# A change to a kernel

A Trainium2 kernel in raw Bass. Each change is traced through the code before it is run; then its result is given, and at the end why.

## The inputs

From the reference program:

~~~python
kernel_name = 'mk_conv_seq_d4_conv_nhwc256_r2_38a86e'
~~~

The reference program's inputs, by name, type and shape:

~~~text
x: float32 [64, 32, 32, 128]
L0_conv_w1: float32 [256, 256]
L0_conv_b1: float32 [256]
L0_conv_w2: float32 [256]
L0_conv_b2: float32 []
L0_conv_w_y: float32 [128]
L1_conv_Wq: float32 [128, 16]
L1_conv_bq: float32 [16]
L1_conv_Wk: float32 [128, 16]
L1_conv_bk: float32 [16]
L1_conv_Wv: float32 [128, 128]
L1_conv_bv: float32 [128]
L1_conv_gamma: float32 []
L2_conv_wq: float32 [128, 16]
L2_conv_bq: float32 [16]
L2_conv_wk: float32 [128, 16]
L2_conv_bk: float32 [16]
L2_conv_wv: float32 [128, 128]
L2_conv_bv: float32 [128]
L3_conv_w1: float32 [256, 256]
L3_conv_b1: float32 [256]
L3_conv_w2: float32 [256]
L3_conv_b2: float32 []
L3_conv_w_y: float32 [128]
~~~

## The kernel

This version passes the check below. Parts that the changes do not touch are left out, as marked.

~~~python
import math
from contextlib import ExitStack
import numpy as np
import concourse.bass as bass
from concourse import mybir
F32 = mybir.dt.float32
F32R = mybir.dt.float32r
ALU = mybir.AluOpType
ACT = mybir.ActivationFunctionType
AX_X = mybir.AxisListType.X
P = 128
SIDE = 32
CELLS = SIDE * SIDE
BATCH = 64
HID = 256
DQK = 16
BANK = 512
# ... lines 18 to 34 left out
            visit(r, y, left)
    return path
LATE, OLD, NEW, STEP, EDGE = range(5)
# ... lines 38 to 44 stand in the diff
    for n, (r, y, x) in enumerate(path):
        earlier = [level[c] for c in neighbours(y, x) if rank[c] < n]
        level[y, x] = max(earlier, default=-1 if (y, x) != (0, 0) else 0) + 1
# ... lines 48 to 60 stand in the diff
        def run(kind, key, n, a, b):
            if ops[kind] and ops[kind][-1][0] == key:
                _, n0, k, a0, b0 = ops[kind][-1]
                follows = all((s is None) == (s0 is None) and (s is None or s == s0 + k)
                              for s, s0 in ((a, a0), (b, b0)))
                if n == n0 + k and follows:
                    ops[kind][-1] = (key, n0, k + 1, a0, b0)
                    return
# ... lines 69 to 82 stand in the diff
            by_turn.setdefault((kind, t), []).append((n, a, b))
            for a, kind, t in terms[2:]:
                by_turn.setdefault((kind, t), []).append((n, None, a))
            if len(near) < 4:
                by_turn.setdefault((EDGE, len(near)), []).append((n, None, None))
            for t, d in enumerate(new, 4 - len(new)):
                by_turn.setdefault((STEP, (t, 4 / len(near))), []).append((n, None, members[lv - 1].index(d)))
        for (kind, turn), terms in sorted(by_turn.items()):
            for n, a, b in terms:
                run(kind, turn, n, a, b)
        for kind, out in ((LATE, sums_late), (OLD, sums_old), (NEW, sums_new)):
# ... lines 94 to 115 stand in the diff
IMAGES = 32
GROUPS = BATCH // IMAGES
HALVES = HID // P
WIDE = max(level_size(lv) for lv in range(LEVELS))
NC = ENDING + 1
LAYERS = 2
JOBS = LAYERS * BATCH
MT = CELLS // P
UNITS = 2 * MT
DEEP = 4
PROBS = 4
ROW_GROUP = P // 2
ROW_GROUPS = [slice(0, ROW_GROUP), slice(ROW_GROUP, P)]
COPIES = 3
# ... lines 130 to 151 stand in the diff
    return 0 <= i < JOBS
def job_layer(i):
    return i // IMAGES % LAYERS
def job_image(i):
    return i // (LAYERS * IMAGES) * IMAGES + i % IMAGES
def half(h):
    return slice(h * BANK, (h + 1) * BANK)
def tile(m):
    return slice(m * P, (m + 1) * P)
def network(nc, ctx, t):
    sb = lambda name, shape, dt=F32: ctx.enter_context(nc.sbuf_tensor(name, shape, dt))
    sem = lambda name: ctx.enter_context(nc.semaphore(name))
    psum = [ctx.enter_context(nc.psum_tensor(f"psum{n}", [P, CELLS], F32)) for n in range(4)]
    inner = [nc.dram_tensor(f"layer{n}_out", [BATCH, P, CELLS], F32, kind="Internal").ap() for n in range(3)]
    scan_in = [t["x_cells"], inner[2]]
    scan_out = [inner[0], t["y_cells"]]
# ... lines 168 to 176 stand in the diff
    w2_col = [sb(f"w2_col{n}", [P, HALVES]) for n in range(2)]
    w2wy = [[sb(f"w2wy{n}_{h}", [P, P]) for h in range(HALVES)] for n in range(2)]
    wy_col = [sb(f"wy_col{n}", [P, 1]) for n in range(2)]
    b2wy = [sb(f"b2wy{n}", [P, 1]) for n in range(2)]
# ... lines 181 to 188 stand in the diff
    shrink = [sb(f"shrink{n}", [P, MT]) for n in range(2)]
    ratio, excess, square, slope, bend, log_sum = (sb(n, [P, MT]) for n in
                                                   ("ratio", "excess", "square", "slope", "bend", "log_sum"))
    shift = [sb(f"shift{n}", [P, 2, STRIP], F32R) for n in range(2)]
    wq_rows = [sb(f"wq_rows{n}", [P, P]) for n in range(LAYERS)]
    wk_rows = [sb(f"wk_rows{n}", [P, ROW_GROUP]) for n in range(LAYERS)]
# ... lines 195 to 198 left out
    bk_rows = [sb(f"bk_rows{n}", [P, 1]) for n in range(LAYERS)]
    wv_sb = [sb(f"wv{n}", [P, P]) for n in range(LAYERS)]
    bv_col = [sb(f"bv_col{n}", [P, 1]) for n in range(LAYERS)]
    gamma_col = sb("gamma_col", [P, 1])
    ident = sb("ident", [P, P])
# ... lines 204 to 217 stand in the diff
    out_stored = [sem(f"out_stored{n}") for n in range(DEEP)]
    k_raw, k_high, k_ready = sem("k_raw"), sem("k_high"), sem("k_ready")
    q_raw, q_high, q_ready = sem("q_raw"), sem("q_high"), sem("q_ready")
    v_raw, v_ready = sem("v_raw"), sem("v_ready")
    rows_ready, row_max, row_summed = sem("rows_ready"), sem("row_max"), sem("row_summed")
    guess_ready, shrink_ready, log_turn, shift_ready = (sem(n) for n in
                                                        ("guess_ready", "shrink_ready", "log_turn", "shift_ready"))
    shift_rows, shift_placed = sem("shift_rows"), sem("shift_placed")
    keys_ready, probs_ready, mixed, out_ready = (sem(n) for n in ("keys_ready", "probs_ready", "mixed", "out_ready"))
    block = ctx.enter_context(nc.Block())
    HEADS_CLEARED = 4 * LAYERS + 4
    HEADS_IN = 16 * ((6 + 3 + 6 + 6 + 2) * LAYERS + 1)
    HEADS_READY = 18
# ... lines 231 to 249 stand in the diff
            sp.dma_start(w1_sum[n][:], w1[P:2 * P, :]).then_inc(scan_weights_in[n], 16)
            sp.dma_start(b1_col[n][:], b1.rearrange("(h p) -> p h", p=P)).then_inc(scan_weights_in[n], 16)
            sp.dma_start(w2_col[n][:], w2.rearrange("(h p) -> p h", p=P)).then_inc(scan_weights_in[n], 16)
            for h in range(HALVES):
                sp.dma_start(w2wy[n][h][:], w_y.rearrange("(a c) -> a c", a=1).to_broadcast([P, P])
                             ).then_inc(scan_weights_in[n], 16)
            sp.dma_start(wy_col[n][:], w_y.rearrange("(c a) -> c a", a=1)).then_inc(scan_weights_in[n], 16)
            sp.dma_start(b2wy[n][:], b2.to_broadcast([P, 1])).then_inc(scan_weights_in[n], 16)
        def load_heads():
            sp.wait_ge(heads_cleared, HEADS_CLEARED)
            for n, (wq, bq, wk, bk, wv, bv) in enumerate(heads):
                for g in range(COPIES):
                    rows = slice(DQK * g, DQK * (g + 1))
                    sp.dma_start(wk_rows[n][:, rows], wk).then_inc(heads_in, 16)
                    for first in (0, ROW_GROUP):
                        rows = slice(first + DQK * g, first + DQK * (g + 1))
                        sp.dma_start(wq_rows[n][:, rows], wq).then_inc(heads_in, 16)
                        sp.dma_start(bq_rows[n][rows, :], bq.rearrange("(d a) -> d a", a=1)).then_inc(heads_in, 16)
                        sp.dma_start(bk_rows[n][rows, :], bk.rearrange("(d a) -> d a", a=1)).then_inc(heads_in, 16)
                sp.dma_start(wv_sb[n][:], wv).then_inc(heads_in, 16)
                sp.dma_start(bv_col[n][:], bv.rearrange("(c a) -> c a", a=1)).then_inc(heads_in, 16)
            sp.dma_start(gamma_col[:], t["L1_conv_gamma"].to_broadcast([P, 1])).then_inc(heads_in, 16)
        def load_image(i):
            if not is_job(i):
                return
            if i >= DEEP:
                sp.wait_ge(out_stored[i % DEEP], 16 * (i // DEEP))
            if job_layer(i) > 0:
# ... lines 278 to 327 stand in the diff
            nc.gpsimd.memset(wq_rows[n][:], 0.0).then_inc(heads_cleared, 1)
            nc.gpsimd.memset(wk_rows[n][:], 0.0).then_inc(heads_cleared, 1)
            nc.gpsimd.memset(bq_rows[n][:], 0.0).then_inc(heads_cleared, 1)
            nc.gpsimd.memset(bk_rows[n][:], 0.0).then_inc(heads_cleared, 1)
        for n in range(2):
            nc.gpsimd.memset(shift[n][:].bitcast(F32), 0.0).then_inc(heads_cleared, 1)
        nc.gpsimd.memset(ident[:], 0.0).then_inc(heads_cleared, 1)
# ... lines 335 to 353 stand in the diff
            s, y, e = total[i % 2], guess[i % 2], shrink[i % 2]
            first, second = (shift[i % 2][:, :, r + TOP_ROW:r + TOP_ROW + MT].rearrange("p h (m a) -> p h m a", a=2)
                             for r in (0, ROW_GROUP))
            value = ratio[:].rearrange("p (h m) -> p h m", h=2)
            turn = LOG_TURNS * i
            pool.wait_ge(shrink_ready, i + 1)
            nc.gpsimd.tensor_tensor(ratio[:], e[:], s[:], ALU.mult).then_inc(log_turn, 1)
            pool.wait_ge(log_turn, turn + 1)
            nc.gpsimd.tensor_scalar(excess[:], ratio[:], -1.0, None, ALU.add).then_inc(log_turn, 1)
            pool.wait_ge(log_turn, turn + 2)
            nc.gpsimd.tensor_tensor(square[:], excess[:], excess[:], ALU.mult).then_inc(log_turn, 1)
            nc.gpsimd.tensor_scalar(slope[:], excess[:], 1.0 / 3.0, -0.5, ALU.mult, ALU.add).then_inc(log_turn, 1)
            pool.wait_ge(log_turn, turn + 4)
            nc.gpsimd.tensor_scalar(bend[:], square[:], -0.25, None, ALU.mult).then_inc(log_turn, 1)
            pool.wait_ge(log_turn, turn + 5)
            nc.gpsimd.tensor_tensor(slope[:], slope[:], bend[:], ALU.add).then_inc(log_turn, 1)
            pool.wait_ge(log_turn, turn + 6)
            nc.gpsimd.tensor_tensor(slope[:], slope[:], square[:], ALU.mult).then_inc(log_turn, 1)
            pool.wait_ge(log_turn, turn + 7)
            nc.gpsimd.tensor_tensor(log_sum[:], slope[:], excess[:], ALU.add).then_inc(log_turn, 1)
            pool.wait_ge(log_turn, turn + 8)
            nc.gpsimd.tensor_tensor(log_sum[:], log_sum[:], y[:], ALU.add).then_inc(log_turn, 1)
            pool.wait_ge(log_turn, turn + 9)
            nc.gpsimd.tensor_tensor(ratio[:], top[i % 2][:], log_sum[:], ALU.subtract).then_inc(log_turn, 1)
            pool.wait_ge(log_turn, turn + 10)
            positive(pool, shift_rows, 2 * (i - 1))
            nc.gpsimd.tensor_copy(first[:, :, :, 0], value).then_inc(log_turn, 1)
            nc.gpsimd.tensor_copy(second[:, :, :, 0], value).then_inc(log_turn, 1)
            pool.wait_ge(log_turn, turn + 12)
            nc.gpsimd.tensor_tensor(first[:, :, :, 1], value, first[:, :, :, 0], ALU.subtract
# ... lines 384 to 397 stand in the diff
            dve.wait_ge(scan_weights_in[n], 16 * 8)
            nc.vector.tensor_scalar(w1_sum[n][:], w1_sum[n][:], 0.25, None, ALU.mult).then_inc(scan_weights_ready, 1)
            nc.vector.tensor_tensor(b2wy[n][:], b2wy[n][:], wy_col[n][:], ALU.mult).then_inc(scan_weights_ready, 1)
            for h in range(HALVES):
                nc.vector.tensor_scalar(w2wy[n][h][:], w2wy[n][h][:], w2_col[n][:, h:h + 1], None,
                                        ALU.mult).then_inc(scan_weights_ready, 1)
            dve.wait_ge(scan_weights_ready, (n + 1) * (2 + HALVES))
        def prepare_heads():
            dve.wait_ge(heads_in, HEADS_IN)
            nc.vector.tensor_copy(ident_r[:], ident[:]).then_inc(heads_ready, 1)
            nc.vector.tensor_tensor(bv_col[0][:], bv_col[0][:], gamma_col[:], ALU.mult).then_inc(heads_ready, 1)
            nc.vector.tensor_scalar(wv_sb[0][:], wv_sb[0][:], gamma_col[:], None, ALU.mult).then_inc(heads_ready, 1)
            turn = 3
            for a, g in LOW_COPY.items():
                first = slice(DQK * g, DQK * (g + 1))
                second = slice(ROW_GROUP + DQK * g, ROW_GROUP + DQK * (g + 1))
                nc.vector.tensor_reduce(low_rows[a][:], ident[:, first], AX_X, ALU.add).then_inc(heads_ready, 1)
                nc.vector.tensor_reduce(other_rows[:], ident[:, second], AX_X, ALU.add).then_inc(heads_ready, 1)
                turn += 2
                dve.wait_ge(heads_ready, turn)
# ... lines 418 to 420 left out
                dve.wait_ge(heads_ready, turn)
            nc.vector.tensor_reduce(top_ones[:], ident[:, TOP_ROW:TOP_ROW + 2], AX_X, ALU.add
                                    ).then_inc(heads_ready, 1)
            nc.vector.tensor_reduce(other_rows[:], ident[:, ROW_GROUP + TOP_ROW:ROW_GROUP + TOP_ROW + 2], AX_X,
                                    ALU.add).then_inc(heads_ready, 1)
            turn += 2
            dve.wait_ge(heads_ready, turn)
            nc.vector.tensor_tensor(top_ones[:], top_ones[:], other_rows[:], ALU.add).then_inc(heads_ready, 1)
            turn += 1
            dve.wait_ge(heads_ready, turn)
            for n in range(LAYERS):
                nc.vector.tensor_tensor(low_bias["k"][n][:], low_rows["k"][:], bk_rows[n][:], ALU.mult
                                        ).then_inc(heads_ready, 1)
                nc.vector.tensor_tensor(low_bias["q"][n][:], low_rows["q"][:], bq_rows[n][:], ALU.mult
                                        ).then_inc(heads_ready, 1)
                turn += 2
                dve.wait_ge(heads_ready, turn)
# ... lines 438 to 494 stand in the diff
                    positive(dve, shift_ready, i - 1)
                dve.wait_ge(rows_ready, MT * i + m + 1)
                nc.vector.reduce_max(top[i % 2][:, m:m + 1], rows_ps[m % 2][:], AX_X, negate=True
                                     ).then_inc(row_max, 1)
        def split_keys(i):
            if is_job(i):
# ... lines 501 to 505 left out
                nc.vector.scalar_tensor_tensor(k[i % 3][:], misc_ps, bk_rows[n][:], k[i % 3][:],
                                               ALU.add, ALU.subtract).then_inc(k_ready, 1)
        def split_queries(i, h):
            if is_job(i):
                n = job_layer(i)
                dve.wait_ge(q_raw, 2 * i + h + 1)
                nc.vector.tensor_scalar(q[i % 3][:, half(h)], misc_ps, low_rows["q"][:], low_bias["q"][n][:],
                                        ALU.mult, ALU.add).then_inc(q_high, 1)
                dve.wait_ge(q_high, 2 * i + h + 1)
                nc.vector.scalar_tensor_tensor(q[i % 3][:, half(h)], misc_ps, bq_rows[n][:], q[i % 3][:, half(h)],
                                               ALU.add, ALU.subtract).then_inc(q_ready, 1)
# ... lines 517 to 521 left out
        def guess_log(i):
            if is_job(i):
                dve.wait_ge(row_summed, MT * (i + 1))
                nc.vector.tensor_scalar(guess[i % 2][:], total[i % 2][:].bitcast(mybir.dt.int32), LN2 / 2.0**23,
                                        -(127.0 - 0.043) * LN2, ALU.mult, ALU.add).then_inc(guess_ready, 1)
        def output(i, h):
            if is_job(i):
                dve.wait_ge(mixed, UNITS * i + MT * (h + 1))
                nc.vector.scalar_tensor_tensor(x[i % DEEP][:, half(h)], mix_ps, bv_col[job_layer(i)][:],
                                               x[i % DEEP][:, half(h)], ALU.add, ALU.add).then_inc(out_ready, 1)
        def attention(j, s):
# ... lines 533 to 543 left out
            if s == 7:
                place_shift(j + 1, 0)
# ... lines 546 to 572 stand in the diff
                nc.scalar.activation(rows_ps[m % 2][:], rows_ps[m % 2][:], ACT.Exp, bias=top[i % 2][:, m:m + 1],
                                     accum_out=total[i % 2][:, m:m + 1]).then_inc(row_summed, 1)
        def values(i, h):
            if is_job(i):
                act.wait_ge(v_raw, 2 * i + h + 1)
                nc.scalar.activation(v[i % 2][:, half(h)], misc_ps, ACT.Copy).then_inc(v_ready, 1)
        def shrink_sums(i):
            if is_job(i):
                act.wait_ge(guess_ready, i + 1)
                nc.scalar.activation(shrink[i % 2][:], guess[i % 2][:], ACT.Exp, scale=-1.0).then_inc(shrink_ready, 1)
        def attention(j, s):
# ... lines 584 to 586 left out
            if s == 5:
                shrink_sums(j + 1)
# ... lines 589 to 637 stand in the diff
            h, n = u // MT, u % MT
            g, m = n % 2, n // 2
            if n == 0:
                pe.wait_ge(shift_placed, 2 * i + h + 1)
            positive(pe, probs_ready, UNITS * i + u - 1)
            nc.tensor.matmul(keys_ps[g], k[i % 3][ROW_GROUPS[g], tile(m)], q[i % 3][ROW_GROUPS[g], half(h)],
                             start=True, stop=True).then_inc(keys_ready, 1)
        def row_energies(i, m):
# ... lines 646 to 653 left out
            for g in range(2):
                mm = nc.tensor.matmul(rows_ps[m % 2][:, half(g)], q[i % 3][ROW_GROUPS[g], tile(m)],
                                      k[i % 3][ROW_GROUPS[g], :], start=True, stop=True)
            mm.then_inc(rows_ready, 1)
        def mix(i, u):
# ... lines 659 to 661 left out
            pe.wait_ge(probs_ready, UNITS * i + u + 1)
            if u == 0:
                pe.wait_ge(v_ready, 2 * i + 2)
# ... lines 665 to 671 stand in the diff
                return
            pe.wait_ge(x_in[i % DEEP], 16 * (i // DEEP + 1))
            positive(pe, q_ready, 2 * i)
            positive(pe, shift_placed, 2 * (i - 1))
            for g in range(2):
                mm = nc.tensor.matmul(misc_ps[ROW_GROUPS[g], :], wk_rows[job_layer(i)][:], x[i % DEEP][:, half(g)],
                                      start=True, stop=True)
            mm.then_inc(k_raw, 1)
# ... lines 680 to 688 left out
        def project_values(i, h):
            if not is_job(i):
                return
            if h == 0:
                pe.wait_ge(q_ready, 2 * min(i + 2, JOBS))
# ... lines 694 to 696 left out
            for m in range(MT // 2):
                mm = nc.tensor.matmul(misc_ps[:, tile(m)], x[i % DEEP][:, tile(h * MT // 2 + m)],
                                      wv_sb[job_layer(i)][:], start=True, stop=True)
            mm.then_inc(v_raw, 1)
        def spread_shift(i, h):
# ... lines 702 to 709 left out
            for m in range(MT // 2):
                mm = nc.tensor.matmul(misc_ps[:, tile(m)], shift[i % 2][:, h, 2 * m:2 * m + P], ident_r[:],
                                      start=True, stop=True)
            mm.then_inc(shift_rows, 1)
        def attention(j, s):
# ... lines 715 to 725 left out
            if s == 7:
                spread_shift(j + 1, 0)
# ... lines 728 to 744 stand in the diff
def kernel(**inputs):
    import concourse.bacc as bacc
    from concourse.bass_utils import run_bass_kernel_spmd
    arrays = {n: np.asarray(a) for n, a in inputs.items()}
    x = arrays.pop("x").reshape(BATCH, CELLS, P)[:, GRID, :]
# ... lines 750 to 754 left out
    t["y_cells"] = nc.dram_tensor("y_cells", [BATCH, P, CELLS], F32, kind="ExternalOutput").ap()
# ... lines 756 to 760 left out
~~~

## The check

Each version is built for the chip and then run in the instruction-level simulator with its race detector on. The run must end, and the outputs must be finite and agree with the reference within bounds. A version can fail by a data race, a semaphore race, a deadlock, NaN or inf, wrong values, a read of memory that it has not written, or a refusal by the build. The simulator fills memory that was never written with NaN and refuses most reads of bytes that still belong to an earlier tile.

## Change 1, to the kernel above

~~~diff
--- before.py
+++ after.py
@@ -38,7 +38,7 @@
 def neighbours(y, x):
     near = ((y - 1, x), (y + 1, x), (y, x - 1), (y, x + 1))
     return [(a, b) for a, b in near if 0 <= a < SIDE and 0 <= b < SIDE]
-def wavefront():
+def levels_of_cells():
     path = spiral_path()
     rank = {(y, x): n for n, (_, y, x) in enumerate(path)}
     level, ring = {}, {}
@@ -48,13 +48,48 @@
         ring[y, x] = r
     ending = {path[n][1:] for n in range(1, CELLS) if n + 1 == CELLS or path[n + 1][0] != path[n][0]}
     order = sorted(level, key=lambda c: (c in ending, level[c], ring[c]))
-    at = {c: n for n, c in enumerate(order)}
-    levels = max(level.values()) + 1
-    members = [[c for c in order if level[c] == lv] for lv in range(levels)]
-    starts = [sum(len([c for c in m if c not in ending]) for m in members[:lv]) for lv in range(levels + 1)]
-    ends = [next((at[c] for c in m if c in ending), None) for m in members]
+    return rank, level, ending, order
+RANK, LEVEL, ENDING_CELLS, ORDER = levels_of_cells()
+LEVELS = max(LEVEL.values()) + 1
+STARTS = [sum(LEVEL[c] < lv and c not in ENDING_CELLS for c in ORDER) for lv in range(LEVELS + 1)]
+OWN_LEVEL = [LEVEL[c] for c in ORDER]
+CHUNK = 96
+WINDOW = 5 * CHUNK
+def chunk_levels():
+    first = [0, 2]
+    for lv in range(2, LEVELS):
+        if STARTS[lv + 1] - STARTS[first[-1]] > CHUNK and lv > first[-1]:
+            first.append(lv)
+    return first + [LEVELS]
+CHUNKS = chunk_levels()
+ENDING = len(CHUNKS) - 1
+def chunk_cells(k):
+    return slice(STARTS[-1], CELLS) if k == ENDING else slice(STARTS[CHUNKS[k]], STARTS[CHUNKS[k + 1]])
+def chunk_size(k):
+    return chunk_cells(k).stop - chunk_cells(k).start
+def chunk_places():
+    places, cursor = {ENDING: 0, 0: chunk_size(ENDING)}, 0
+    kept = chunk_size(ENDING) + chunk_size(0)
+    for k in range(1, ENDING):
+        if cursor + chunk_size(k) > WINDOW:
+            cursor = 0
+        places[k] = kept + cursor
+        cursor += chunk_size(k)
+    return places, kept + WINDOW
+PLACES, ARENA = chunk_places()
+PLACE = [PLACES[k] + n for k in range(ENDING + 1) for n in range(chunk_size(k))]
+def chunk_places_of(k):
+    return slice(PLACES[k], PLACES[k] + chunk_size(k))
+def earlier_tenants(k):
+    mine = range(PLACES[k], PLACES[k] + chunk_size(k))
+    return [e for e in range(1, k) if k < ENDING and set(mine) & set(range(PLACES[e], PLACES[e] + chunk_size(e)))]
+def wavefront():
+    at = {c: PLACE[n] for n, c in enumerate(ORDER)}
+    position = {c: n for n, c in enumerate(ORDER)}
+    members = [[c for c in ORDER if LEVEL[c] == lv] for lv in range(LEVELS)]
+    ends = [next((at[c] for c in m if c in ENDING_CELLS), None) for m in members]
     sums_late, sums_old, sums_new, steps, edges = [], [], [], [], []
-    first_read, last_read = [level[c] for c in order], [level[c] for c in order]
+    first_read, last_read = list(OWN_LEVEL), list(OWN_LEVEL)
     for lv, cells in enumerate(members):
         ops = {kind: [] for kind in (LATE, OLD, NEW, STEP, EDGE)}
         by_turn = {}
@@ -69,14 +104,14 @@
             ops[kind].append((key, n, 1, a, b))
         for n, c in enumerate(cells):
             near = neighbours(*c)
-            late = sorted((d for d in near if rank[d] > rank[c]), key=rank.get, reverse=True)
-            early = sorted((d for d in near if rank[d] < rank[c]), key=rank.get)
-            old = [d for d in early if level[d] < lv - 1]
-            new = [d for d in early if level[d] == lv - 1]
-            assert all(level[d] > lv for d in late) and len(late + old) > 0 and len(late + old + new) == len(near)
+            late = sorted((d for d in near if RANK[d] > RANK[c]), key=RANK.get, reverse=True)
+            early = sorted((d for d in near if RANK[d] < RANK[c]), key=RANK.get)
+            old = [d for d in early if LEVEL[d] < lv - 1]
+            new = [d for d in early if LEVEL[d] == lv - 1]
+            assert all(LEVEL[d] > lv for d in late) and len(late + old) > 0 and len(late + old + new) == len(near)
             for d in near:
-                first_read[at[d]] = min(first_read[at[d]], lv)
-                last_read[at[d]] = max(last_read[at[d]], lv)
+                first_read[position[d]] = min(first_read[position[d]], lv)
+                last_read[position[d]] = max(last_read[position[d]], lv)
             terms = ([(at[d], LATE, t) for t, d in enumerate(late)] + [(at[d], OLD, t) for t, d in enumerate(old)]
                      + [(at[d], NEW, t) for t, d in enumerate(new, 4 - len(new))])
             (a, _, _), (b, kind, t) = terms[:2]
@@ -94,22 +129,11 @@
             out.append([o[1:] for o in ops[kind]])
         steps.append([(n, k, b, factor) for (_, factor), n, k, _, b in ops[STEP]])
         edges.append([(n, k, count) for count, n, k, _, _ in ops[EDGE]])
-    grid = np.array([y * SIDE + x for y, x in order])
-    return grid, starts, ends, sums_late, sums_old, sums_new, steps, edges, first_read, last_read
-GRID, STARTS, ENDS, SUMS_LATE, SUMS_OLD, SUMS_NEW, STEPS, EDGES, FIRST_READ, LAST_READ = wavefront()
-LEVELS = len(STARTS) - 1
-def chunk_levels():
-    first = [0, 2]
-    for lv in range(2, LEVELS):
-        if STARTS[lv + 1] - STARTS[first[-1]] > CELLS // 8 and lv > first[-1]:
-            first.append(lv)
-    return first + [LEVELS]
-CHUNKS = chunk_levels()
-ENDING = len(CHUNKS) - 1
+    grid = np.array([y * SIDE + x for y, x in ORDER])
+    return grid, ends, sums_late, sums_old, sums_new, steps, edges, first_read, last_read
+GRID, ENDS, SUMS_LATE, SUMS_OLD, SUMS_NEW, STEPS, EDGES, FIRST_READ, LAST_READ = wavefront()
 def level_size(lv):
     return STARTS[lv + 1] - STARTS[lv] + (ENDS[lv] is not None)
-def chunk_cells(k):
-    return slice(STARTS[-1], CELLS) if k == ENDING else slice(STARTS[CHUNKS[k]], STARTS[CHUNKS[k + 1]])
 def positive(engine, semaphore, value):
     if not isinstance(value, int) or value > 0:
         engine.wait_ge(semaphore, value)
@@ -130,22 +154,35 @@
 LOW_COPY = {"q": 0, "k": 1}
 TOP_ROW = 54
 STRIP = P + MT
+EARLY = JOBS - 12
 LN2 = math.log(2.0)
-OWN_LEVEL = [lv for lv in range(LEVELS) for _ in range(STARTS[lv], STARTS[lv + 1])]
-OWN_LEVEL += [lv for lv in range(LEVELS) if ENDS[lv] is not None]
-def late_count(lv):
-    return sum(len(SUMS_LATE[v]) for v in range(lv))
-def turn_count(lv):
-    return sum(len(kind[v]) for kind in (SUMS_OLD, SUMS_NEW, EDGES, STEPS) for v in range(lv))
-LATE_ROUND, TURN_ROUND = late_count(LEVELS), turn_count(LEVELS)
+JOIN = 64
+A, B, BOTH = range(3)
+STREAMS = (A, B, BOTH)
+SPAN = {A: range(JOIN), B: range(JOIN), BOTH: range(JOIN, LEVELS)}
+PICTURES = {A: slice(0, IMAGES), B: slice(IMAGES, BATCH), BOTH: slice(0, BATCH)}
+def count(c):
+    return PICTURES[c].stop - PICTURES[c].start
+def levels_done(n, c, lv):
+    return n * len(SPAN[c]) + lv + 1 - SPAN[c].start
+def late_count(n, c, lv):
+    per = [len(SUMS_LATE[v]) for v in SPAN[c]]
+    return n * sum(per) + sum(per[:lv - SPAN[c].start])
+def step_turns(c, lv):
+    return len(STEPS[lv]) * (2 if (c, lv) == (BOTH, JOIN) else 1)
+def turn_count(n, c, lv):
+    per = [len(SUMS_OLD[v]) + len(SUMS_NEW[v]) + len(EDGES[v]) + step_turns(c, v) for v in SPAN[c]]
+    return n * sum(per) + sum(per[:lv - SPAN[c].start])
+def streams_at(lv):
+    return (A, B) if lv < JOIN else (BOTH,)
 def own_parts(lv):
     n = STARTS[lv + 1] - STARTS[lv]
-    return [(0, n, STARTS[lv])] * (n > 0) + ([(n, 1, ENDS[lv])] if ENDS[lv] is not None else [])
-def columns(t, lv, o=0, k=None):
-    n = level_size(lv)
-    return t[:, 0:IMAGES * n].rearrange("p (b n) -> p b n", b=IMAGES)[:, :, o:o + (n if k is None else k)]
-def cells(t, lv):
-    return t[:, :, 0:level_size(lv)]
+    return [(0, n, PLACE[STARTS[lv]])] * (n > 0) + ([(n, 1, ENDS[lv])] if ENDS[lv] is not None else [])
+def columns(t, c, lv, o=0, k=None):
+    n, b = level_size(lv), count(c)
+    return t[:, 0:b * n].rearrange("p (b n) -> p b n", b=b)[:, :, o:o + (n if k is None else k)]
+def cells(t, c, lv):
+    return t[:, PICTURES[c], 0:level_size(lv)]
 def first_chunks(lv, first_use):
     return [k for k in range(NC) if min(first_use[chunk_cells(k)]) == lv]
 def is_job(i):
@@ -168,9 +205,10 @@
     scan_weights = [[t[f"L{n}_conv_{w}"] for w in ("w1", "b1", "w2", "b2", "w_y")] for n in (0, 3)]
     heads = [[t[f"L1_conv_{w}"] for w in ("Wq", "bq", "Wk", "bk", "Wv", "bv")],
              [t[f"L2_conv_{w}"] for w in ("wq", "bq", "wk", "bk", "wv", "bv")]]
-    arena = sb("arena", [P, IMAGES, CELLS])
-    near = [sb(f"near{n}", [P, IMAGES, WIDE]) for n in range(2)]
-    hidden = [sb(f"hidden{h}", [P, IMAGES, WIDE]) for h in range(HALVES)]
+    arena = sb("arena", [P, BATCH, ARENA])
+    shared = [sb(f"shared{n}", [P, BATCH * WIDE]) for n in range(4)]
+    near = [shared[n][:].rearrange("p (b n) -> p b n", b=BATCH) for n in range(2)]
+    hidden = [shared[2 + h][:].rearrange("p (b n) -> p b n", b=BATCH) for h in range(HALVES)]
     w1_own = [sb(f"w1_own{n}", [P, HID]) for n in range(2)]
     w1_sum = [sb(f"w1_sum{n}", [P, HID]) for n in range(2)]
     b1_col = [sb(f"b1_col{n}", [P, HALVES]) for n in range(2)]
@@ -181,8 +219,8 @@
     x = [sb(f"x{n}", [P, CELLS]) for n in range(DEEP)]
     q = [sb(f"q{n}", [P, CELLS], F32R) for n in range(3)]
     k = [sb(f"k{n}", [P, BANK], F32R) for n in range(3)]
-    v = [sb(f"v{n}", [P, CELLS]) for n in range(2)]
-    probs = [sb(f"probs{n}", [P, BANK]) for n in range(PROBS)]
+    v = shared[:2]
+    probs = [shared[2 + n // 2][:, half(n % 2)] for n in range(PROBS)]
     top = [sb(f"top{n}", [P, MT]) for n in range(2)]
     total = [sb(f"total{n}", [P, MT]) for n in range(2)]
     guess = [sb(f"guess{n}", [P, MT]) for n in range(2)]
@@ -204,14 +242,17 @@
     ident_r = sb("ident_r", [P, P], F32R)
     rows_ps, keys_ps = [psum[0], psum[3]], [psum[1][:, half(h)] for h in range(2)]
     mix_ps, misc_ps = psum[2][:, half(0)], psum[2][:, half(1)]
-    pre = [[psum[n][:, half(h)] for h in range(HALVES)] for n in range(2)]
-    step = [psum[2][:, half(n)] for n in range(2)]
+    def pre(c, lv, h):
+        return psum[c if c != BOTH else 3 * (1 - lv % 2)][:, half(h)]
+    def step(c, lv):
+        return psum[2][:, half(c)] if c != BOTH else psum[1][:, half(lv % 2)]
     scan_weights_in = [sem(f"scan_weights_in{n}") for n in range(2)]
     scan_weights_ready = sem("scan_weights_ready")
-    loaded = [sem(f"loaded{c}") for c in range(NC)]
-    stored = [sem(f"stored{c}") for c in range(NC)]
-    late_ready, near_turn, pre_ready = sem("late_ready"), sem("near_turn"), sem("pre_ready")
-    tanh_ready, step_ready, updated = sem("tanh_ready"), sem("step_ready"), sem("updated")
+    loaded = [[sem(f"loaded{g}_{k}") for k in range(NC)] for g in range(GROUPS)]
+    stored = [[sem(f"stored{g}_{k}") for k in range(NC)] for g in range(GROUPS)]
+    late_ready, near_turn, pre_ready, tanh_ready, step_ready, updated = (
+        [sem(f"{name}{c}") for c in STREAMS]
+        for name in ("late_ready", "near_turn", "pre_ready", "tanh_ready", "step_ready", "updated"))
     heads_cleared, ident_filled, heads_in, heads_ready = (sem(n) for n in
                                                           ("heads_cleared", "ident_filled", "heads_in", "heads_ready"))
     x_in = [sem(f"x_in{n}") for n in range(DEEP)]
@@ -231,19 +272,20 @@
     LOG_TURNS = 13
     @block.sync
     def _(sp):
-        def load(r, c):
-            if r > 0:
-                sp.wait_ge(stored[c], 16 * r)
-                sp.wait_ge(updated, (r - 1) * LEVELS + max(LAST_READ[chunk_cells(c)]) + 1)
-            images = slice(r % GROUPS * IMAGES, (r % GROUPS + 1) * IMAGES)
-            sp.dma_start(arena[:, :, chunk_cells(c)],
-                         scan_in[r // GROUPS][images, :, chunk_cells(c)].rearrange("b c n -> c b n")
-                         ).then_inc(loaded[c], 16)
-        def store(r, c):
-            sp.wait_ge(updated, r * LEVELS + max(OWN_LEVEL[chunk_cells(c)]) + 1)
-            images = slice(r % GROUPS * IMAGES, (r % GROUPS + 1) * IMAGES)
-            sp.dma_start(scan_out[r // GROUPS][images, :, chunk_cells(c)].rearrange("b c n -> c b n"),
-                         arena[:, :, chunk_cells(c)]).then_inc(stored[c], 16)
+        def wait_level(g, n, lv):
+            c = g if lv < JOIN else BOTH
+            sp.wait_ge(updated[c], levels_done(n, c, lv))
+        def load(n, g, k):
+            for e in earlier_tenants(k):
+                sp.wait_ge(stored[g][e], 16 * (n + 1))
+                wait_level(g, n, max(LAST_READ[chunk_cells(e)]))
+            sp.dma_start(arena[:, PICTURES[g], chunk_places_of(k)],
+                         scan_in[n][PICTURES[g], :, chunk_cells(k)].rearrange("b c n -> c b n")
+                         ).then_inc(loaded[g][k], 16)
+        def store(n, g, k):
+            wait_level(g, n, max(OWN_LEVEL[chunk_cells(k)]))
+            sp.dma_start(scan_out[n][PICTURES[g], :, chunk_cells(k)].rearrange("b c n -> c b n"),
+                         arena[:, PICTURES[g], chunk_places_of(k)]).then_inc(stored[g][k], 16)
         def load_scan_weights(n):
             w1, b1, w2, b2, w_y = scan_weights[n]
             sp.dma_start(w1_own[n][:], w1[0:P, :]).then_inc(scan_weights_in[n], 16)
@@ -278,50 +320,47 @@
                 e = i - IMAGES
                 sp.wait_ge(out_stored[e % DEEP], 16 * (e // DEEP + 1))
             elif i % IMAGES == 0:
-                for c in range(NC):
-                    sp.wait_ge(stored[c], 16 * (i // (LAYERS * IMAGES) + 1))
+                for k in range(NC):
+                    sp.wait_ge(stored[i // (LAYERS * IMAGES)][k], 16)
             sp.dma_start(x[i % DEEP][:], inner[job_layer(i)][job_image(i), :, :]).then_inc(x_in[i % DEEP], 16)
         def store_image(i):
             if is_job(i):
                 sp.wait_ge(out_ready, 2 * i + 2)
                 sp.dma_start(inner[job_layer(i) + 1][job_image(i), :, :], x[i % DEEP][:]
                              ).then_inc(out_stored[i % DEEP], 16)
-        def scan(r, follow):
-            for c in range(ENDING - 1):
-                store(r, c)
-                if follow and c >= 2:
-                    load(r + 1, c - 1)
-            if follow:
-                load(r + 1, 0)
-            store(r, ENDING)
-            if follow:
-                load(r + 1, ENDING)
-                load(r + 1, ENDING - 2)
-            store(r, ENDING - 1)
-            if follow:
-                load(r + 1, ENDING - 1)
+        def first_loads(n, g):
+            for k in (0, ENDING, *range(1, ENDING)):
+                if not earlier_tenants(k):
+                    load(n, g, k)
+        def follow(n):
+            done = {("store", k): max(OWN_LEVEL[chunk_cells(k)]) for k in range(NC)}
+            done |= {("load", k): max(max(LAST_READ[chunk_cells(e)]) for e in earlier_tenants(k))
+                     for k in range(NC) if earlier_tenants(k)}
+            for what, k in sorted(done, key=lambda d: (done[d], d[0] == "load", d[1])):
+                for g in range(GROUPS):
+                    (store if what == "store" else load)(n, g, k)
         with nc.allow_non_contiguous_dma(reason="small weight columns"):
             load_scan_weights(0)
-            for c in (ENDING, *range(ENDING)):
-                load(0, c)
+            first_loads(0, A)
             load_scan_weights(1)
+            first_loads(0, B)
             load_heads()
-            for r in range(GROUPS):
-                scan(r, r + 1 < GROUPS)
+            follow(0)
             for j in range(-3, JOBS + 1):
                 for s in range(MT):
                     if s == 2:
                         store_image(j - 1)
                     if s == 4:
                         load_image(j + 3)
+                if j == EARLY:
+                    first_loads(1, A)
             for b in range(DEEP):
                 sp.wait_ge(out_stored[b], 16 * (JOBS // DEEP))
-            for c in (ENDING, *range(ENDING)):
-                load(GROUPS, c)
-            for r in range(GROUPS, 2 * GROUPS):
-                scan(r, r + 1 < 2 * GROUPS)
-            for c in range(NC):
-                sp.wait_ge(stored[c], 16 * 2 * GROUPS)
+            first_loads(1, B)
+            follow(1)
+            for g in range(GROUPS):
+                for k in range(NC):
+                    sp.wait_ge(stored[g][k], 16 * 2)
     @block.gpsimd
     def _(pool):
         for n in range(LAYERS):
@@ -335,19 +374,23 @@
         pool.wait_ge(heads_cleared, 4 * LAYERS + 3)
         nc.gpsimd.affine_select(out=ident[:], in_=ident[:], compare_op=ALU.not_equal, fill=1.0,
                                 base=0, pattern=[[-1, P]], channel_multiplier=1).then_inc(heads_cleared, 1)
-        def late_sums(r, lv):
-            for c in first_chunks(lv, FIRST_READ):
-                pool.wait_ge(loaded[c], 16 * (r + 1))
+        def late_sums(n, c, lv):
+            for g in (A, B) if c == BOTH else (c,):
+                for k in first_chunks(lv, FIRST_READ):
+                    pool.wait_ge(loaded[g][k], 16 * (n + 1))
             if lv >= 2:
-                pool.wait_ge(pre_ready, (r * LEVELS + lv - 1) * HALVES)
-            else:
-                positive(pool, pre_ready, r * LEVELS * HALVES)
-            for n, (o, w, s0, s1) in enumerate(SUMS_LATE[lv]):
-                out = near[lv % 2][:, :, o:o + w]
+                for e in STREAMS if c == BOTH else (c,):
+                    if lv - 2 in SPAN[e]:
+                        pool.wait_ge(pre_ready[e], levels_done(n, e, lv - 2) * HALVES)
+            turn = late_count(n, c, lv)
+            for o, w, s0, s1 in SUMS_LATE[lv]:
+                out = near[lv % 2][:, PICTURES[c], o:o + w]
                 if s0 is None:
-                    pool.wait_ge(late_ready, r * LATE_ROUND + late_count(lv) + n)
-                in0 = out if s0 is None else arena[:, :, s0:s0 + w]
-                nc.gpsimd.tensor_tensor(out, in0, arena[:, :, s1:s1 + w], ALU.add).then_inc(late_ready, 1)
+                    pool.wait_ge(late_ready[c], turn)
+                in0 = out if s0 is None else arena[:, PICTURES[c], s0:s0 + w]
+                nc.gpsimd.tensor_tensor(out, in0, arena[:, PICTURES[c], s1:s1 + w], ALU.add
+                                        ).then_inc(late_ready[c], 1)
+                turn += 1
         def log_sums(i):
             if not is_job(i):
                 return
@@ -384,14 +427,15 @@
                                     ).then_inc(log_turn, 1)
             nc.gpsimd.tensor_tensor(second[:, :, :, 1], value, first[:, :, :, 0], ALU.subtract
                                     ).then_inc(shift_ready, 1)
-        for r in range(GROUPS):
+        def scan(n):
             for lv in range(LEVELS):
-                late_sums(r, lv)
+                for c in streams_at(lv):
+                    late_sums(n, c, lv)
+        scan(0)
         for j in range(-2, JOBS + 1):
             log_sums(j + 1)
-        for r in range(GROUPS, 2 * GROUPS):
-            for lv in range(LEVELS):
-                late_sums(r, lv)
+        pool.wait_ge(mixed, UNITS * JOBS)
+        scan(1)
     @block.vector
     def _(dve):
         def prepare_scan(n):
@@ -438,57 +482,72 @@
                 nc.vector.tensor_tensor(bk_rows[n][:], bk_rows[n][:], top_ones[:], ALU.add).then_inc(heads_ready, 1)
                 turn += 1
             dve.wait_ge(heads_ready, HEADS_READY)
-        def sums(r, lv):
-            dve.wait_ge(late_ready, r * LATE_ROUND + late_count(lv + 1))
-            turn = r * TURN_ROUND + turn_count(lv)
+        def sums(n, c, lv):
+            dve.wait_ge(late_ready[c], late_count(n, c, lv + 1))
+            turn = turn_count(n, c, lv)
             if SUMS_OLD[lv]:
-                dve.wait_ge(updated, r * LEVELS + lv - 1)
-            n = 0
-            for op in (*SUMS_OLD[lv], *SUMS_NEW[lv]):
-                o, w, s0, s1 = op
-                out = near[lv % 2][:, :, o:o + w]
-                if s0 is None and n > 0:
-                    dve.wait_ge(near_turn, turn + n)
-                in0 = out if s0 is None else arena[:, :, s0:s0 + w]
-                if n < len(SUMS_OLD[lv]):
-                    nc.vector.tensor_tensor(out, in0, arena[:, :, s1:s1 + w], ALU.add).then_inc(near_turn, 1)
+                for e in STREAMS if c == BOTH else (c,):
+                    if lv - 2 in SPAN[e]:
+                        dve.wait_ge(updated[e], levels_done(n, e, lv - 2))
+            done = 0
+            for o, w, s0, s1 in (*SUMS_OLD[lv], *SUMS_NEW[lv]):
+                out = near[lv % 2][:, PICTURES[c], o:o + w]
+                if s0 is None and done > 0:
+                    dve.wait_ge(near_turn[c], turn + done)
+                in0 = out if s0 is None else arena[:, PICTURES[c], s0:s0 + w]
+                in1 = arena[:, PICTURES[c], s1:s1 + w]
+                if done < len(SUMS_OLD[lv]):
+                    nc.vector.tensor_tensor(out, in0, in1, ALU.add).then_inc(near_turn[c], 1)
                 else:
-                    nc.vector.scalar_tensor_tensor(out, arena[:, :, s1:s1 + w], b2wy[r // GROUPS][:], in0,
-                                                   ALU.add, ALU.add).then_inc(near_turn, 1)
-                n += 1
-            for o, w, count in EDGES[lv]:
-                out = near[lv % 2][:, :, o:o + w]
-                if n > 0:
-                    dve.wait_ge(near_turn, turn + n)
-                nc.vector.tensor_scalar(out, out, 4.0 / count, None, ALU.mult).then_inc(near_turn, 1)
-                n += 1
-        def add_steps(r, lv):
-            n = len(SUMS_OLD[lv]) + len(SUMS_NEW[lv]) + len(EDGES[lv])
-            turn = r * TURN_ROUND + turn_count(lv)
-            dve.wait_ge(near_turn, turn + n)
-            written = set()
-            for o, w, s1, factor in STEPS[lv]:
-                if written & set(range(o, o + w)):
-                    dve.wait_ge(near_turn, turn + n)
-                written |= set(range(o, o + w))
-                out = near[lv % 2][:, :, o:o + w]
-                nc.vector.scalar_tensor_tensor(out, columns(step[(lv - 1) % 2], lv - 1, s1, w), factor, out,
-                                               ALU.mult, ALU.add).then_inc(near_turn, 1)
-                n += 1
-        def update(r, lv):
-            dve.wait_ge(step_ready, r * LEVELS + lv + 1)
-            if lv + 1 < LEVELS:
-                add_steps(r, lv + 1)
-            for o, w, position in own_parts(lv):
-                own = arena[:, :, position:position + w]
-                ins = nc.vector.scalar_tensor_tensor(own, columns(step[lv % 2], lv, o, w), b2wy[r // GROUPS][:], own,
+                    nc.vector.scalar_tensor_tensor(out, in1, b2wy[n][:], in0, ALU.add, ALU.add
+                                                   ).then_inc(near_turn[c], 1)
+                done += 1
+            for o, w, near_cells in EDGES[lv]:
+                out = near[lv % 2][:, PICTURES[c], o:o + w]
+                if done > 0:
+                    dve.wait_ge(near_turn[c], turn + done)
+                nc.vector.tensor_scalar(out, out, 4.0 / near_cells, None, ALU.mult).then_inc(near_turn[c], 1)
+                done += 1
+        def add_steps(n, c, lv):
+            done = len(SUMS_OLD[lv]) + len(SUMS_NEW[lv]) + len(EDGES[lv])
+            turn = turn_count(n, c, lv)
+            dve.wait_ge(near_turn[c], turn + done)
+            for e in streams_at(lv - 1):
+                dve.wait_ge(step_ready[e], levels_done(n, e, lv - 1))
+                written = set()
+                for o, w, s1, factor in STEPS[lv]:
+                    if written & set(range(o, o + w)):
+                        dve.wait_ge(near_turn[c], turn + done)
+                    written |= set(range(o, o + w))
+                    out = near[lv % 2][:, PICTURES[e], o:o + w]
+                    nc.vector.scalar_tensor_tensor(out, columns(step(e, lv - 1), e, lv - 1, s1, w), factor, out,
+                                                   ALU.mult, ALU.add).then_inc(near_turn[c], 1)
+                    done += 1
+        def update(n, c, lv):
+            dve.wait_ge(step_ready[c], levels_done(n, c, lv))
+            for o, w, place in own_parts(lv):
+                own = arena[:, PICTURES[c], place:place + w]
+                ins = nc.vector.scalar_tensor_tensor(own, columns(step(c, lv), c, lv, o, w), b2wy[n][:], own,
                                                      ALU.add, ALU.add)
-            ins.then_inc(updated, 1)
-        def scan(r):
-            for lv in range(LEVELS):
+            ins.then_inc(updated[c], 1)
+        def scan(n):
+            for c in (A, B):
+                sums(n, c, 1)
+            for lv in range(JOIN - 1):
+                for c in (A, B):
+                    add_steps(n, c, lv + 1)
+                    update(n, c, lv)
+                    if lv + 2 < JOIN:
+                        sums(n, c, lv + 2)
+            sums(n, BOTH, JOIN)
+            add_steps(n, BOTH, JOIN)
+            for c in (A, B):
+                update(n, c, JOIN - 1)
+            for lv in range(JOIN, LEVELS):
                 if lv + 1 < LEVELS:
-                    sums(r, lv + 1)
-                update(r, lv)
+                    sums(n, BOTH, lv + 1)
+                    add_steps(n, BOTH, lv + 1)
+                update(n, BOTH, lv)
         def row_maximum(i, m):
             if is_job(i):
                 if m == 0:
@@ -546,27 +605,26 @@
             if s == 0:
                 place_shift(j, 1)
         prepare_scan(0)
-        for r in range(GROUPS):
-            scan(r)
+        scan(0)
         prepare_heads()
         prepare_scan(1)
         for j in range(-2, JOBS + 1):
             for s in range(MT):
                 attention(j, s)
-        for r in range(GROUPS, 2 * GROUPS):
-            scan(r)
+        dve.wait_ge(mixed, UNITS * JOBS)
+        scan(1)
     @block.scalar
     def _(act):
-        def squash(r, lv):
+        def squash(n, c, lv):
             for h in range(HALVES):
-                act.wait_ge(pre_ready, (r * LEVELS + lv) * HALVES + h + 1)
-                nc.scalar.activation(cells(hidden[h], lv), columns(pre[lv % 2][h], lv), ACT.Tanh,
-                                     bias=b1_col[r // GROUPS][:, h:h + 1]).then_inc(tanh_ready, 1)
+                act.wait_ge(pre_ready[c], (levels_done(n, c, lv) - 1) * HALVES + h + 1)
+                nc.scalar.activation(cells(hidden[h], c, lv), columns(pre(c, lv, h), c, lv), ACT.Tanh,
+                                     bias=b1_col[n][:, h:h + 1]).then_inc(tanh_ready[c], 1)
         def exponentials(i, u):
             if is_job(i):
                 act.wait_ge(keys_ready, UNITS * i + u + 1)
                 positive(act, mixed, UNITS * i + u - PROBS + 1)
-                nc.scalar.activation(probs[u % PROBS][:], keys_ps[u % 2], ACT.Exp).then_inc(probs_ready, 1)
+                nc.scalar.activation(probs[u % PROBS], keys_ps[u % 2], ACT.Exp).then_inc(probs_ready, 1)
         def row_sums(i, m):
             if is_job(i):
                 act.wait_ge(row_max, MT * i + m + 1)
@@ -589,49 +647,61 @@
             if s in (5, 6):
                 values(j + 1, s - 5)
         act.wait_ge(scan_weights_in[0], 16 * 8)
-        for r in range(GROUPS):
-            for lv in range(LEVELS):
-                squash(r, lv)
+        for lv in range(LEVELS):
+            for c in streams_at(lv):
+                squash(0, c, lv)
+        act.wait_ge(updated[BOTH], len(SPAN[BOTH]))
         act.wait_ge(heads_in, HEADS_IN)
         act.wait_ge(scan_weights_in[1], 16 * 8)
         for j in range(-2, JOBS + 1):
             for s in range(MT):
                 attention(j, s)
-        for r in range(GROUPS, 2 * GROUPS):
-            for lv in range(LEVELS):
-                squash(r, lv)
+        act.wait_ge(mixed, UNITS * JOBS)
+        for lv in range(LEVELS):
+            for c in streams_at(lv):
+                squash(1, c, lv)
     @block.tensor
     def _(pe):
-        def own_products(r, lv):
-            for c in first_chunks(lv, OWN_LEVEL):
-                pe.wait_ge(loaded[c], 16 * (r + 1))
+        def own_products(n, c, lv):
+            for g in (A, B) if c == BOTH else (c,):
+                for k in first_chunks(lv, OWN_LEVEL):
+                    pe.wait_ge(loaded[g][k], 16 * (n + 1))
             for h in range(HALVES):
-                for n, (o, w, position) in enumerate(own_parts(lv)):
-                    nc.tensor.matmul(columns(pre[lv % 2][h], lv, o, w), w1_own[r // GROUPS][:, tile(h)],
-                                     arena[:, :, position:position + w], start=(n == 0), stop=False,
+                for m, (o, w, place) in enumerate(own_parts(lv)):
+                    nc.tensor.matmul(columns(pre(c, lv, h), c, lv, o, w), w1_own[n][:, tile(h)],
+                                     arena[:, PICTURES[c], place:place + w], start=(m == 0), stop=False,
                                      skip_group_check=True)
-        def near_products(r, lv):
+        def near_products(n, c, lv):
             if lv == 0:
-                pe.wait_ge(late_ready, r * LATE_ROUND + late_count(1))
+                pe.wait_ge(late_ready[c], late_count(n, c, 1))
             else:
-                pe.wait_ge(near_turn, r * TURN_ROUND + turn_count(lv + 1))
+                pe.wait_ge(near_turn[c], turn_count(n, c, lv + 1))
             for h in range(HALVES):
-                nc.tensor.matmul(columns(pre[lv % 2][h], lv), w1_sum[r // GROUPS][:, tile(h)],
-                                 cells(near[lv % 2], lv), start=False, stop=True,
-                                 skip_group_check=True).then_inc(pre_ready, 1)
-        def steps(r, lv):
+                nc.tensor.matmul(columns(pre(c, lv, h), c, lv), w1_sum[n][:, tile(h)],
+                                 cells(near[lv % 2], c, lv), start=False, stop=True,
+                                 skip_group_check=True).then_inc(pre_ready[c], 1)
+        def steps(n, c, lv):
             for h in range(HALVES):
-                pe.wait_ge(tanh_ready, (r * LEVELS + lv) * HALVES + h + 1)
-                mm = nc.tensor.matmul(columns(step[lv % 2], lv), w2wy[r // GROUPS][h][:], cells(hidden[h], lv),
+                pe.wait_ge(tanh_ready[c], (levels_done(n, c, lv) - 1) * HALVES + h + 1)
+                mm = nc.tensor.matmul(columns(step(c, lv), c, lv), w2wy[n][h][:], cells(hidden[h], c, lv),
                                       start=(h == 0), stop=(h == HALVES - 1))
-            mm.then_inc(step_ready, 1)
-        def scan(r):
-            own_products(r, 0)
-            for lv in range(LEVELS):
-                near_products(r, lv)
-                steps(r, lv)
+            mm.then_inc(step_ready[c], 1)
+        def scan(n):
+            for c in (A, B):
+                own_products(n, c, 0)
+                near_products(n, c, 0)
+            for lv in range(JOIN):
+                for c in (A, B):
+                    steps(n, c, lv)
+                    if lv + 1 < JOIN:
+                        own_products(n, c, lv + 1)
+                        near_products(n, c, lv + 1)
+            own_products(n, BOTH, JOIN)
+            for lv in range(JOIN, LEVELS):
+                near_products(n, BOTH, lv)
+                steps(n, BOTH, lv)
                 if lv + 1 < LEVELS:
-                    own_products(r, lv + 1)
+                    own_products(n, BOTH, lv + 1)
         def key_energies(i, u):
             if not is_job(i):
                 return
@@ -665,7 +735,7 @@
             if m == 0:
                 positive(pe, out_ready, 2 * i + h)
             t = m % 2 * (MT // 2) + m // 2
-            nc.tensor.matmul(mix_ps, v[i % 2][:, tile(t)], probs[u % PROBS][:], start=(m == 0),
+            nc.tensor.matmul(mix_ps, v[i % 2][:, tile(t)], probs[u % PROBS], start=(m == 0),
                              stop=(m == MT - 1)).then_inc(mixed, 1)
         def project_keys(i):
             if not is_job(i):
@@ -728,17 +798,15 @@
             for u in (2 * s - 2, 2 * s - 1):
                 mix(j + u // UNITS, u % UNITS)
         pe.wait_ge(scan_weights_ready, 2 + HALVES)
-        for r in range(GROUPS):
-            scan(r)
+        scan(0)
         pe.wait_ge(heads_ready, HEADS_READY)
-        pe.wait_ge(updated, GROUPS * LEVELS)
+        pe.wait_ge(updated[BOTH], len(SPAN[BOTH]))
         for j in range(-2, JOBS + 1):
             for s in range(MT):
                 attention(j, s)
         pe.wait_ge(scan_weights_ready, 2 * (2 + HALVES))
         pe.wait_ge(out_ready, 2 * JOBS)
-        for r in range(GROUPS, 2 * GROUPS):
-            scan(r)
+        scan(1)
 def build(nc, t):
     with ExitStack() as ctx:
         network(nc, ctx, t)
~~~

### Trace

1. The diff, hunk by hunk.
- `levels_of_cells`, `CHUNK = 96`, `WINDOW`, `PLACES`: the arena becomes a window of reused places, and sums index by `PLACE`.
- `JOIN = 64`, streams A, B, BOTH: new counts `levels_done`, `late_count`, `turn_count`.
- SBUF: `arena` becomes [P, 64, ARENA]. Four `shared` buffers hold near/hidden and also v/probs.
- PSUM: `pre` is psum[0] for A, psum[1] for B, and psum[3]/psum[0] by parity for BOTH. `step` is psum[2] half(c) for A/B, and psum[1] half(lv%2) for BOTH.
- Semaphores become per stream, and `loaded`/`stored` per group and chunk.
- SP: `load`, `store`, `first_loads`, `follow`, and an early load at j=116.
- Pool, DVE, ACT and PE: per-stream loops, plus waits on `mixed` and `updated[BOTH]`.

2. Shapes. `spiral_path` is left out. The `(0, 0)` default and the early load of endings fit rings visited inner first. Under that reading WIDE=16 and LEVELS=122. From level 60 on at most 8 rings are active, so BOTH at level 64 needs at most 64*8=512 columns, one bank. A and B need 32*16=512. `shared` is 64*16=1024 columns, which `v` needs, and `probs` takes halves of 512. These widths agree with `JOIN = 64`.

3. Space. Chunk ENDING is 16 cells and chunk 0 is 15+16=31, so ARENA=16+31+480=527. The arena grows from 131072 to 134912 bytes, +3840. near/hidden go from 8192 to 16384 bytes, and v and probs (16384) disappear as separate buffers. The net change is -4352 bytes, which closes space. Semaphores grow by a few dozen, with about 13 chunks.

4. Arena reuse. Is a place overwritten too soon, or waited for too late? Chunk k takes the place of about k-5, at worst k-4. A cell in the window is read up to about 8 levels after its own and about 7 before. Three chunks of at least 6 levels lie between, so the last read is at L+8 and the first use no sooner than about L+12. `load` waits `stored[g][e]` and `wait_level(... LAST_READ ...)`. `follow` sorts by that level, stores before loads on a tie. No cycle appears.

5. Early load. At j=116 `first_loads(1, A)` reads `inner[2]`, images 0..31, written by jobs 32..63. `load_image(119)` has waited `out_stored[3]` for 16*29, and its neighbours cover the other buffers. Scan 0's use of the arena is over: `load_image(0)` and `load_image(64)` wait on all `stored[0][k]` and `stored[1][k]`, and the last of these follows `updated[BOTH]` at 58. Ordered.

6. Aliases. Before attention, ACT writes v and probs after `act.wait_ge(updated[BOTH], len(SPAN[BOTH]))`, which follows the last near, tanh and step. Before scan 1, Pool, DVE and ACT all wait `mixed` at UNITS*JOBS, the last read of v and probs by PE. Closed for SBUF. PE waits `out_ready` before reusing psum[2].

7. near buffers. Pool at level lv waits `pre_ready` for lv-2 in every stream that holds it. At 64 these are A and B at 62, and at 65 they are A and B at 63. Where a level without late sums has `SUMS_OLD`, its wait on `updated` for lv-2 covers the write. Counts at the join: `add_steps(BOTH, 64)` runs its list for A and for B, and `step_turns` doubles it. They agree.

8. pre banks. A has one pair of banks for all levels. PE runs `steps(A, lv)`, which waits both tanh increments of lv, before `own_products(A, lv+1)`. So ACT has finished reading. The same holds for B, and for psum[1] when `steps(BOTH, 64)` takes it, because `steps(B, 63)` waited the tanh of B at 63.

9. step banks. The old code alternated `step[lv % 2]`; A and B now have a single bank each. What orders DVE's `update(c, lv)`, which reads step(c), before PE's `steps(c, lv+1)`, which overwrites it with `start=(h == 0)`? DVE order in a trip is `add_steps(c, lv+1)`, `update(c, lv)`, `sums(c, lv+2)`. PE gets to `steps(c, lv+1)` through near_turn of `add_steps(c, lv+1)`, which comes before the update. That alone gives no order.

10. Middle trip, lv=10, stream A. PE runs steps(A,10), near(A,11), steps(B,10), near(B,11), steps(A,11). near(B,11) waits `near_turn[B]` from add_steps(B,11), which DVE issues after update(A,10). The Trainium skill's PSUM page describes the VectorE queue as strict FIFO, so the other stream's turn covers the read. For B, steps(B,11) comes after near(A,12), whose add_steps(A,12) follows update(B,10). Covered too.

11. Last trip before the join. DVE at lv=62: add_steps(A,63), update(A,62), add_steps(B,63), update(B,62); there are no `sums`, since 64 < JOIN is false. PE at lv=62 ends with near(B,63), waiting `near_turn[B]` up to add_steps(B,63). At lv=63 it runs steps(A,63), and `if lv + 1 < JOIN` is false, so near(A,64) and its wait are absent. It goes directly to steps(B,63).
- steps(A,63) is covered by near(B,63), which is later than update(A,62).
- steps(B,63) waits only `tanh_ready[B]` at 127 and 128 (in scan 0), which come from pre_ready of near(B,63), which comes from add_steps(B,63).

12. Could another path close it? ACT's squash waits only `pre_ready`. PE's `loaded` waits reach SP waits on far older levels. steps(A,63) goes back to add_steps(A,63), earlier still. PE has no wait on `updated` inside a scan. So update(B,62) reading psum[2] half(1), and the matmul of steps(B,63) writing the same bank and partitions, are unordered. In time the DVE read likely comes first, since two matmuls and a tanh intervene, but no semaphore says so. The PSUM page of the Trainium skill asks for a guard by bank × quadrant.

13. BOTH levels. `step` alternates halves of psum[1]. steps(BOTH, lv) needs update(lv-2) done, and add_steps(lv) follows it on DVE. Closed. `pre` alternates psum[3] and psum[0], away from DVE's reads. The skipped stream exchange at the join is the only hole.

14. Forecast. Space, windows, aliases and counts hold. The single step bank of B at level 63 loses the turn that orders it at every other level, in both scans. A detector that goes by ordering reports a PSUM race there. Values would probably be right by timing, and this leaves some chance of a pass.

Verdict before the run: it fails with a data race (chance of passing: 30 in 100).

### Result

The version failed with a data race.

~~~text
RaceCondition: Single-core race (core 0)
READ(shared0) without proper synchronization with prior op WRITE(shared0) which is DVE instruction #17, but this READ is only synchronized with DVE instructions through #15.
Prior Instruction I-6345 : DVE TensorScalarPtr wait:S[near_turn0]>=6 out=[dt.float32@shared0_set+1:[[1024, 128], [16, 32], [1, 14]]] in=[dt.float32@arena_set+32:[[33792, 128], [528, 32], [1, 14]], dt.float32@b2wy0_set:[[1, 128], [1, 1]], dt.float32@shared0_set+1:[[1024, 128], [16, 32], [1, 14]]] op0=AluOpType.add reverse0=False op1=AluOpType.add reverse1=False apply_transpose=False is_tensor_scalar_addr=False is_scalar_tensor_tensor=True is_tensor_tensor_scan=False negate_second_output=False  update:S[near_turn0]++1
Current Instruction I-6347 : DVE TensorScalarPtr wait:S[near_turn0]>=7 out=[dt.float32@shared0_set:[[1024, 128], [1, 512]]] in=[dt.float32@arena_set+32:[[33792, 128], [528, 32], [1, 16]], dt.float32@b2wy0_set:[[1, 128], [1, 1]], dt.float32@shared0_set:[[1024, 128], [1, 512]]] op0=AluOpType.add reverse0=False op1=AluOpType.add reverse1=False apply_transpose=False is_tensor_scalar_addr=False is_scalar_tensor_tensor=True is_tensor_tensor_scan=False negate_second_output=False  update:S[near_turn0]++1
~~~

## Trying a fix

I-6345 writes shared0, which is near[0], for stream A in sums, and I-6347 reads it back after near_turn0>=7. The read is synchronized with DVE instructions only through #15, but the write is #17. By the code's count, the write that waited for 6 makes turn 7, so earlier extra increments used that number up. The new line for e in streams_at(lv - 1) in add_steps gives (A, B) below JOIN even when c is one stream. Each STEPS entry then runs twice on near_turn[c] and adds to the other stream's near, while step_turns counts it once. A repair must visit both streams only for BOTH at JOIN. Correcting the count instead would leave the doubled sums. Separately, trace steps 9 to 12 hold: PE's steps(B,63) needs a wait on update(B,62).

~~~diff
--- before.py
+++ after.py
@@ -513,5 +513,5 @@
             turn = turn_count(n, c, lv)
             dve.wait_ge(near_turn[c], turn + done)
-            for e in streams_at(lv - 1):
+            for e in streams_at(lv - 1) if c == BOTH else (c,):
                 dve.wait_ge(step_ready[e], levels_done(n, e, lv - 1))
                 written = set()
@@ -682,4 +682,6 @@
                                  skip_group_check=True).then_inc(pre_ready[c], 1)
         def steps(n, c, lv):
+            if c != BOTH:
+                positive(pe, updated[c], levels_done(n, c, lv - 1))
             for h in range(HALVES):
                 pe.wait_ge(tanh_ready[c], (levels_done(n, c, lv) - 1) * HALVES + h + 1)
~~~

Each near_turn of A and B now rises once per counted operation, and only level 64 doubles its steps, as step_turns says. The wait on updated orders both single step banks, including B at level 63. DVE reaches update(c, lv - 1) without needing steps(c, lv), so no cycle appears; at level 0 the count is 0 or an earlier scan's full 64. The remaining risk is a fault in arena reuse or in the scan and attention handover that the early stop hid. Chance of passing: 77 in 100.

The patched version passed the check.

The pass confirms the two hunks together; the patched version was not run on a chip. The patch cures the fault and keeps the streams and the shared buffers. The wait on `updated` repeats an existing order except for B at level 63, and no run tested that hunk alone. "steps 9 to 12 hold" is too wide: in the failing version the surplus increments break the cover claimed in steps 10 and 11.

## Why change 1 failed

An increment that a wait for at least a count leaves out is safe if it is ordered after the wait, or after the increments that the wait counts. The surplus increments of `add_steps` are ordered after neither, so they can meet the count before the write that the wait is meant to cover. The Trainium skill's VectorE page adds that the DRAIN does not make a same-engine read-after-write safe. Before the change, `add_steps` made one pass, as counted, and alternating `step` banks gave each read a level's slack; one bank needs the read ordered before the overwrite. A chip would likely be harmed by the surplus increments and the extra additions (not run).

The trace in hindsight. The outcome was forecast by a wrong cause: step 12's PSUM pair is not the reported one.

- Step 7 checked counts only at the join. Its "They agree" holds for stream BOTH, but not for A and B below the join.
- Step 14's "counts hold" is therefore false, and so is step 13's "the only hole". Step 14's "the turn that orders it at every other level" and "Values would probably be right by timing" are false as well: the surplus increments meet the `near_turn` waits early.
- Step 10's "the other stream's turn covers the read" is false, and so is step 11's "covered by near(B,63)": surplus increments meet those turns early.
- Step 3's "ARENA=16+31+480=527" is false: the pitch gives 33792 / 64 = 528, so the arena is 135168 bytes, +4096, and the net change is -4096. That step rested on the left-out `spiral_path`.

The pitch 1024 confirms WIDE=16. The hazard between update(B,62) and steps(B,63) is real by the code, though not reported. The patched version closes it with the wait on `updated[c]`.

To carry over. When one loop is split into streams with their own semaphores, run the shared helper for each single stream as well as for the join, and compare its real increments with the count function that feeds the waits.
